# A change to a kernel

A Trainium2 kernel in raw Bass. Each change is traced through the code before it is run; then its result is given, and at the end why.

## The inputs

The reference program's inputs, by name, type and shape:

~~~text
x: float32 [4, 256, 256]
fside_BxSxS_0: float32 [4, 256, 256]
cond_512: float32 [4, 64]
L0_cond_w: float32 [256]
L0_cond_u: float32 [256]
L0_ffn_weight1: bfloat16 [704, 256]
L0_ffn_weight2: bfloat16 [704, 256]
L0_ffn_weight3: bfloat16 [256, 704]
L1_cond_w: float32 [256]
L1_cond_u: float32 [256]
L1_ffn_router_w: float32 [256, 8]
L1_ffn_gate_w: float32 [8, 256, 256]
L1_ffn_up_w: float32 [8, 256, 256]
L1_ffn_down_w: float32 [8, 256, 256]
L1_ffn_shared_gate_w: float32 [256, 256]
L1_ffn_shared_up_w: float32 [256, 256]
L1_ffn_shared_down_w: float32 [256, 256]
L2_cond_w: float32 [256]
L2_cond_u: float32 [256]
L2_ffn_w_gate: float32 [1024, 256]
L2_ffn_w_up: float32 [1024, 256]
L2_ffn_w_down: float32 [256, 1024]
L2_ffn_ln_weight: float32 [1024]
L3_cond_w: float32 [256]
L3_cond_u: float32 [256]
L3_ffn_ln1_w: float32 [256]
L3_ffn_ln2_w: float32 [256]
L3_ffn_wq: float32 [256, 2048]
L3_ffn_wk: float32 [256, 2048]
L3_ffn_wv: float32 [256, 2048]
L3_ffn_wo: float32 [2048, 256]
L3_ffn_gate_w: float32 [16, 256]
L3_ffn_eg_w: float32 [16, 176, 256]
L3_ffn_eu_w: float32 [16, 176, 256]
L3_ffn_ed_w: float32 [16, 256, 176]
L3_ffn_sg_w: float32 [352, 256]
L3_ffn_su_w: float32 [352, 256]
L3_ffn_sd_w: float32 [256, 352]
~~~

## The kernel

This version passes the check below. Parts that the changes do not touch are left out, as marked.

~~~python
import math
import struct
from contextlib import ExitStack
import concourse.bass as bass
from concourse import mybir
F32 = mybir.dt.float32
F32R = mybir.dt.float32r
BF16 = mybir.dt.bfloat16
ALU = mybir.AluOpType
ACT = mybir.ActivationFunctionType
AX = mybir.AxisListType
P = 128
BATCH, SEQ, D = 4, 256, 256
T = BATCH * SEQ
KD = D // P
W = 512
NCH = KD * T // W
LAYERS = 4
# ... lines 19 to 39 left out
COLSA, COLSB = 5 * D, 6 * D
class Kit:
    def __init__(self, nc):
        self.nc, self.numbers = nc, []
    def numbered(self, name):
        self.numbers.append(self.nc.alloc_semaphore(name=name))
# ... lines 46 to 51 stand in the diff
    k.X = sb("X", [P, KD, T], F32)
    k.XC = sb("XC", [P, KD, T], F32)
# ... lines 54 to 56 left out
def make_gain(nc, k, sb, sem):
    k.V = sb("V", [P, KD, T], F32)
# ... lines 59 to 78 left out
    k.g_done = sem("g_done")
ORDER = [0, 2, 1, 3]
def chunk(t, j):
    return halves(t)[:, bass.ds(j * W, W)]
# ... lines 83 to 92 left out
def gain_pool(pool, k, c):
    layer, j = gain_layer(c)
    if c >= 2:
        pool.wait_ge(k.g_done, c - 1)
    pool.wait_ge(k.capped, 2 + layer)
    pool.tensor_tensor(k.WV[:, c % 2], chunk(k.EUK[layer][:], j), chunk(k.V[:], j), ALU.mult).then_inc(k.g_w, 1)
def gain_den(pe, k, c, den):
    layer, j = gain_layer(c)
    slot = gain_slot(c)
    if c >= 1:
        pe.wait_ge(k.g_done, c)
# ... lines 104 to 107 left out
    pe.matmul(den[:], k.IDF[:], chunk(k.EUK[layer][:], j), start=False, stop=True).then_inc(k.g_sum, 1)
def gain_num(pe, k, c, num):
    slot = gain_slot(c)
# ... lines 111 to 123 left out
class GainVector:
    def __init__(self, v, k, c):
        self.v, self.k, self.c, self.slot = v, k, c, gain_slot(c)
        self.layer, self.j = gain_layer(c)
        self.at = 2 * (NCH * self.layer + self.j)
# ... lines 129 to 147 left out
    def add(self):
# ... lines 149 to 183 left out
def cond_scalar(act, k, s):
    for n in range(NCH):
        if s.res is not None:
            act.wait_ge(s.res, n + 1)
        sigmoid(act, k, s, n)
def sigmoid(act, k, s, n):
    if n >= 2:
        act.wait_ge(s.xc, n - 1)
    act.activation(s.SG[:, n % 2], chunk(k.X[:], ORDER[n]), ACT.Sigmoid).then_inc(s.sig, 1)
# ... lines 193 to 195 left out
def cond_vector(v, k, s, par, acc):
    def residual(n):
        j = ORDER[n]
        v.tensor_tensor(chunk(k.X[:], j), chunk(k.X[:], j), acc[j][:], ALU.add).then_inc(s.res, 1)
    residual(0)
    residual(1)
    for n, j in enumerate(ORDER):
        if n + 2 < NCH:
            residual(n + 2)
        v.wait_ge(s.sig, n + 1)
        conditioned(v, k, s, par, n)
def conditioned(v, k, s, par, n):
    j = ORDER[n]
    for b in range(2):
        at = slice(b * SEQ, (b + 1) * SEQ)
        gf = k.GF[:, 2 * (j % 2) + b:2 * (j % 2) + b + 1]
        mm = v.scalar_tensor_tensor(chunk(k.XC[:], j)[:, at], s.SG[:, n % 2, at], gf, chunk(k.GAIN[:, par], j)[:, at],
                                    ALU.mult, ALU.mult)
    mm.then_inc(s.xc, 1)
def low(v, k, s, XH, XL, n):
    v.wait_ge(s.xh, n + 1)
    v.tensor_tensor(chunk(XL[:], ORDER[n]), chunk(k.XC[:], ORDER[n]), chunk(XH[:], ORDER[n]).bitcast(F32),
                    ALU.subtract).then_inc(s.xl, 1)
class Cond:
    def __init__(self, name, sb, sem, residual, SG=None):
        self.SG = sb(f"SG_{name}", [P, 2, W], F32) if SG is None else SG
        self.res = sem(f"res_{name}") if residual else None
        self.sig = sem(f"sig_{name}")
        self.xc = sem(f"xc_{name}")
        self.xh = sem(f"xh_{name}")
        self.xl = sem(f"xl_{name}")
def layer0(nc, k, io):
# ... lines 228 to 231 left out
    RING = 4
    with ExitStack() as ctx:
        def sb(name, shape, dt):
            return ctx.enter_context(nc.sbuf_tensor(name, shape, dt))
        def sem(name):
            return k.numbered(name)
        banks = k.banks
# ... lines 239 to 271 left out
        XH = sb("XH0", [P, KD, T], F32R)
        XL = sb("XL0", [P, KD, T], F32R)
        S = sb("S0", [P, 2, W], F32)
        scal_d = nc.dram_tensor("block_max", (3 * NB,), BF16).ap()
        deq_d = nc.dram_tensor("block_scale", (3 * NB,), BF16).ap()
        cond = Cond("l0", sb, sem, residual=False)
        with nc.sbuf_tensor("STEP", [P, RING, COLSA], BF16) as STEP, nc.sbuf_tensor("MARK", [P, RING, COLSB], BF16) as MARK:
            pass
        H = sb("H0", [P, 4, W], F32)
# ... lines 281 to 290 left out
        block = ctx.enter_context(nc.Block())
        @block.sync
        def _(sp):
# ... lines 294 to 312 left out
        def _(pool):
# ... lines 314 to 335 left out
        def _(act):
# ... lines 337 to 351 left out
            def marks(part, n0, lo, hi):
                at, cols, _ = part
# ... lines 354 to 397 left out
        def _(v):
# ... lines 399 to 408 left out
            def scale(part):
                at, cols, _ = part
# ... lines 411 to 434 left out
            def steps(part, n0, lo, hi):
                at, cols, _ = part
# ... lines 437 to 535 left out
        def _(pe):
            pe.wait_ge(consts, 12)
            def sum_part(part, weight, of, first, last):
                _, cols, where = part
# ... lines 540 to 669 left out
    at = LOGITS1 + RANKS1 + START1
# ... lines 671 to 690 left out
    return 2 + 4 * m
def keep_tile(m):
    return 4 + 4 * m
def layer1(nc, k, io):
    NT = T // P
    with ExitStack() as ctx:
        def sb(name, shape, dt):
            return ctx.enter_context(nc.sbuf_tensor(name, shape, dt))
        def sem(name):
            return k.numbered(name)
        banks = k.banks
        acc = [banks[4 + j] for j in range(NCH)]
# ... lines 703 to 718 left out
        tiles = sb("tiles1", [P, E1], F32)
# ... lines 720 to 725 left out
        which = sb("which1", [P, TILES1], F32)
# ... lines 727 to 730 left out
        SS = sb("SS1", [P, 2, W], F32)
# ... lines 732 to 737 left out
        RAW = sb("RAW2", [P, KD * FF2], F32)
        xs_d = nc.dram_tensor("sorted_x", (TILES1 * P, D), F32).ap()
        ys_d = nc.dram_tensor("sorted_y", (TILES1 * P, D), F32).ap()
        cond = Cond("l1", sb, sem, residual=True, SG=SS)
        (r_in, ws_in, we_in, zeros, zeroed, made, consts, logits, turned, rt, sc, xtok, hot_sum, pos, scat, xt_turned, xt,
         s_up, s_silu, s_h, up, silu, h, h_turned, hf, down, y, acc_sum) = [sem(n + "_1") for n in """r_in ws_in we_in zeros zeroed made
            consts logits turned route score xtok hot_sum pos scat xt_turned xt s_up s_silu s_h up silu h h_turned hf down y
            acc_sum""".split()]
        (raw_in, absd, wmean, factor, rounded, tern) = [sem(n + "_1") for n in "raw_in absd wmean factor rounded tern".split()]
# ... lines 747 to 753 left out
        def each(t):
            return t.rearrange("p (t o) -> p t o", o=1).to_broadcast([P, NT, E1])
        def over_tokens(t):
            return t.rearrange("p (o e) -> p o e", o=1).to_broadcast([P, NT, E1])
        block = ctx.enter_context(nc.Block())
        @block.sync
        def _(sp):
            sp.dma_start(RW[:], io["l1_router"]).then_inc(r_in, 16)
            sp.wait_ge(made, 1)
            sp.dma_start(xs_d.rearrange("(j p) d -> p j d", p=P),
                         ZERO[:].rearrange("p (o d) -> p o d", o=1).to_broadcast([P, TILES1, D])).then_inc(zeroed, 16)
            sp.dma_start(WS[:], io["l1_experts"][0]).then_inc(ws_in, 16)
            sp.dma_start(WE[:].rearrange("p (e c) -> p e c", e=E1),
                         io["l1_experts"][1:].rearrange("e p c -> p e c")).then_inc(we_in, 16)
            sp.dma_start(RAW[:], io["l2_w"][:, 0]).then_inc(raw_in, 16)
# ... lines 769 to 775 left out
            for j in range(TILES1):
# ... lines 777 to 780 left out
                for m in range(1, 3):
                    if j == keep_tile(m - 1) - 2:
                        sp.wait_ge(tern, m)
                        sp.dma_start(RAW[:], io["l2_w"][:, m]).then_inc(raw_in, 16)
        @block.gpsimd
        def _(pool):
            pool.memset(ZERO[:], 0.0).then_inc(made, 1)
# ... lines 788 to 791 left out
            pool.memset(BEFORE[:], 1.0).then_inc(made, 1)
            pool.wait_ge(made, 2)
# ... lines 794 to 814 left out
        def _(act):
# ... lines 816 to 833 left out
            def product(j):
                act.wait_ge(h_turned, j + 1)
                if j >= 2:
                    act.wait_ge(down, j - 1)
                act.activation(HF[:, j % 2], banks[3][:, 0:F1], ACT.Copy).then_inc(hf, 1)
# ... lines 839 to 870 left out
        def _(v):
# ... lines 872 to 933 left out
        def _(pe):
# ... lines 935 to 1040 left out
            mm.then_inc(acc_sum, 1)
HALF2 = T // P // 2
# ... lines 1043 to 1048 stand in the diff
        def sem(name):
            return k.numbered(name)
        banks = k.banks
# ... lines 1052 to 1063 left out
        S = sb("S2", [P, 2, W], F32)
        H = sb("H2", [P, NT, FF2], F32)
# ... lines 1066 to 1077 left out
        cond = Cond("l2", sb, sem, residual=True, SG=S)
        (ln_in, made, turn, amx, sx, q32, qb, turnq, qt, gate_up, silu, hid, sq, lnd, hmx, post, root, hr, hq, turnh, ht,
         down, ot, turno) = [sem(n + "_2") for n in """ln_in made turn amx sx q32 qb turnq qt gate_up silu hid sq lnd hmx post
            root hr hq turnh ht down ot turno""".split()]
        token_banks = [(banks[0], banks[1]), (banks[5], banks[7])]
        def turnh_bank(u):
            return half_banks[5] if u < LATE2 else half_banks[u % 2]
        def down_bank(u):
            return (banks[7] if u < LATE2 else banks[2 + u % 2])[:, 0:D]
        LATE2 = NT - EARLY2
# ... lines 1088 to 1106 stand in the diff
                act.activation(QT[:, n].rearrange("p h t -> p (h t)"), half_banks[4 + 2 * n], ACT.Copy).then_inc(qt, 1)
            def gates(t):
# ... lines 1109 to 1114 left out
            def squares(t):
                act.wait_ge(hid, 2 * t + 2)
                if t >= 1:
                    act.wait_ge(sq, t)
                act.activation(SQ[:], H[:, t], ACT.Square, accum_out=ss[:, t:t + 1]).then_inc(sq, 1)
            def roots(n):
                act.wait_ge(made, 1)
                act.wait_ge(sq, parts[n].stop)
                act.activation(rt[:, parts[n]], ss[:, parts[n]], ACT.Sqrt, bias=EPS[:], scale=1.0 / FF2).then_inc(root, 1)
            def product_turned(u):
                act.wait_ge(turnh, u + 1)
                if u >= 2:
                    act.wait_ge(down, u - 1)
                act.activation(HT[:, u % 2], turnh_bank(u), ACT.Copy).then_inc(ht, 1)
            def out(u):
                act.wait_ge(down, u + 1)
                act.wait_ge(turno, u - 1)
                act.wait_ge(post, 6 * (1 + u // EARLY2))
                act.activation(OT[:, u % 2], down_bank(u), ACT.Copy, scale=i2[:, u:u + 1]).then_inc(ot, 1)
# ... lines 1134 to 1137 left out
            for t in range(1, EARLY2):
# ... lines 1139 to 1141 left out
                squares(t - 1)
            squares(EARLY2 - 1)
            roots(0)
            for u in range(LATE2):
                t = EARLY2 + u
                gates(t)
# ... lines 1148 to 1160 stand in the diff
                half = tokens(n)
                for b in range(2):
                    at = HALF2 * n + 2 * b
                    v.wait_ge(turn, 2 * n + b + 1)
                    v.tensor_reduce(AM[:, at:at + 2], token_banks[n][b][:].rearrange("p (t d) -> p t d", d=D), AX.X,
                                    ALU.max, apply_absolute_value=True).then_inc(amx, 1)
                v.wait_ge(amx, 2 * n + 2)
                v.tensor_scalar(AM[:, half], AM[:, half], 1e-5, None, ALU.max).then_inc(sx, 1)
                v.wait_ge(sx, 5 * n + 1)
                v.reciprocal(AR[:, half], AM[:, half]).then_inc(sx, 1)
                v.wait_ge(sx, 5 * n + 2)
                v.tensor_scalar(SX[:, half], AR[:, half], 127.0, None, ALU.mult).then_inc(sx, 1)
                v.wait_ge(sx, 5 * n + 3)
                for i in range(HALF2):
                    t = n * HALF2 + i
                    v.tensor_scalar(Q32[:, n, i * D:(i + 1) * D], token_banks[n][i // 2][:, (i % 2) * D:(i % 2 + 1) * D],
                                    SX[:, t:t + 1], ROUND, ALU.mult, ALU.add).then_inc(q32, 1)
# ... lines 1178 to 1180 left out
                v.tensor_scalar(KG[:, half], AM[:, half], KW[:, 0:1], 1.0 / 127.0, ALU.mult, ALU.mult).then_inc(sx, 1)
                v.tensor_scalar(KU[:, half], AM[:, half], KW[:, 1:2], 1.0 / 127.0, ALU.mult, ALU.mult).then_inc(sx, 1)
            def maxima(t):
                v.wait_ge(lnd, t + 1)
                v.tensor_reduce(mx[:, t:t + 1], H[:, t], AX.X, ALU.max, apply_absolute_value=True).then_inc(hmx, 1)
# ... lines 1186 to 1191 left out
            def factors(n):
                half = parts[n]
                v.wait_ge(root, n + 1)
                v.reciprocal(rstd[:, half], rt[:, half]).then_inc(post, 1)
                v.wait_ge(post, 6 * n + 1)
                v.wait_ge(hmx, parts[n].stop)
                v.tensor_tensor(m2[:, half], mx[:, half], rstd[:, half], ALU.mult).then_inc(post, 1)
                v.wait_ge(post, 6 * n + 2)
                v.tensor_scalar(m2[:, half], m2[:, half], 1e-5, None, ALU.max).then_inc(post, 1)
                v.wait_ge(post, 6 * n + 3)
                v.reciprocal(m2r[:, half], m2[:, half]).then_inc(post, 1)
                v.wait_ge(post, 6 * n + 4)
                v.scalar_tensor_tensor(s2[:, half], m2r[:, half], 127.0, rstd[:, half], ALU.mult, ALU.mult).then_inc(post, 1)
                v.tensor_scalar(i2[:, half], m2[:, half], KW[:, 2:3], 1.0 / 127.0, ALU.mult, ALU.mult).then_inc(post, 1)
                v.wait_ge(post, 6 * n + 6)
            def rounds(u):
                v.tensor_scalar(H[:, u], H[:, u], s2[:, u:u + 1], ROUND, ALU.mult, ALU.add).then_inc(hr, 1)
                v.wait_ge(hr, u + 1)
                if u >= 2:
                    v.wait_ge(turnh, u - 1)
                v.tensor_scalar(HQ[:, u % 2], H[:, u], ROUND + 127.0, ROUND, ALU.min, ALU.subtract).then_inc(hq, 1)
            def out(u):
                v.wait_ge(down, u + 1)
                v.tensor_scalar(OT[:, u % 2], down_bank(u), i2[:, u:u + 1], None, ALU.mult).then_inc(ot, 1)
# ... lines 1216 to 1228 left out
            rounds(LATE2)
            maxima(EARLY2)
            out(1)
            rounds(LATE2 + 1)
# ... lines 1233 to 1242 stand in the diff
                    t = n * HALF2 + i
                    for h in range(KD):
# ... lines 1245 to 1267 left out
            def turn_hidden(u):
                pe.wait_ge(hq, u + 1)
                if u == 1:
                    pe.wait_ge(ht, 1)
                if u >= LATE2 + 2:
                    pe.wait_ge(ht, u - 1)
                if u == LATE2:
                    pe.wait_ge(hid, 2 * NT)
                for c in range(CHUNKS2):
                    mm = pe.transpose(turnh_bank(u)[:, c * P:(c + 1) * P], HQ[:, u % 2, c * P:(c + 1) * P], k.IDB[:])
                mm.then_inc(turnh, 1)
            def product(u):
                pe.wait_ge(ht, u + 1)
                if u == 1:
                    pe.wait_ge(ot, 1)
                if u >= LATE2 + 2:
                    pe.wait_ge(ot, u - 1)
                for c in range(CHUNKS2):
                    mm = pe.matmul(down_bank(u), HT[:, u % 2, c * P:(c + 1) * P], WT[:, 2, c * D:(c + 1) * D],
                                   start=(c == 0), stop=(c == CHUNKS2 - 1))
                mm.then_inc(down, 1)
            def back(u):
                pe.wait_ge(ot, u + 1)
                for h in range(KD):
                    mm = pe.transpose(banks[4 + 2 * h + u // HALF2][:, (u % HALF2) * P:(u % HALF2 + 1) * P],
                                      OT[:, u % 2, h * P:(h + 1) * P], k.IDF[:])
                mm.then_inc(turno, 1)
# ... lines 1295 to 1302 left out
            for u in range(LATE2):
                gates(EARLY2 + u)
# ... lines 1305 to 1319 stand in the diff
        self.XH = sb("XH3", [P, KD, T], F32R)
        self.XL = sb("XL3", [P, KD, T], F32R)
# ... lines 1322 to 1325 left out
class Norm:
    def __init__(self, name, sem, k, tiles, col, sum_banks, spread_banks):
        self.k, self.t, self.col, self.sum_banks, self.spread_banks = k, tiles, col, sum_banks, spread_banks
        self.sq, self.sums, self.mean, self.root, self.rec, self.spread, self.xn, self.xh, self.xl = [
            sem(f"{n}_{name}") for n in "sq sums mean root rec spread xn xh xl".split()]
    def squares(self, act, n):
        for j in ORDER[2 * n:2 * n + 2]:
            act.activation(chunk(self.t.SQ[:], j), chunk(self.k.XC[:], j), ACT.Square).then_inc(self.sq, 1)
    def add_up(self, pe, n):
        pe.wait_ge(self.sq, 2 * n + 2)
        for t in range(4):
            at = (4 * n + t) * P
            for h in range(KD):
                mm = pe.matmul(self.sum_banks[n][:, t:t + 1], self.t.SQ[:, h, at:at + P], self.k.ONES[:, 0:1],
                               start=(h == 0), stop=(h == KD - 1))
        mm.then_inc(self.sums, 1)
    def means(self, v, n):
        t = slice(4 * n, 4 * n + 4)
        v.wait_ge(self.sums, n + 1)
        v.tensor_scalar(self.t.ms[:, t], self.sum_banks[n][:, 0:4], 1.0 / D, EPS3, ALU.mult, ALU.add).then_inc(self.mean, 1)
    def roots(self, act, n):
        t = slice(4 * n, 4 * n + 4)
        act.wait_ge(self.mean, n + 1)
        act.activation(self.t.rt[:, t], self.t.ms[:, t], ACT.Sqrt).then_inc(self.root, 1)
# ... lines 1350 to 1353 left out
    def spread_out(self, pe, n):
        pe.wait_ge(self.rec, n + 1)
        for t in range(4):
            mm = pe.matmul(self.spread_banks[n][:, t * P:(t + 1) * P],
                           self.t.rstd[:, 4 * n + t:4 * n + t + 1].to_broadcast([P, P]), self.k.IDF[:], start=True,
                           stop=True)
        mm.then_inc(self.spread, 1)
    def normalise(self, v, n):
        v.wait_ge(self.spread, n + 1)
        for j in ORDER[2 * n:2 * n + 2]:
            v.scalar_tensor_tensor(chunk(self.t.HN[:], j), chunk(self.k.XC[:], j),
                                   self.t.LN[:, self.col, j // 2:j // 2 + 1], self.spread_banks[n][:], ALU.mult,
                                   ALU.mult).then_inc(self.xn, 1)
    def high(self, act, n):
        for i in (2 * n, 2 * n + 1):
            act.wait_ge(self.xn, i + 1)
            j = ORDER[i]
            act.activation(chunk(self.t.XH[:], j), chunk(self.t.HN[:], j), ACT.Copy).then_inc(self.xh, 1)
    def low(self, v, n):
        for i in (2 * n, 2 * n + 1):
            v.wait_ge(self.xh, i + 1)
            j = ORDER[i]
            v.tensor_tensor(chunk(self.t.XL[:], j), chunk(self.t.HN[:], j), chunk(self.t.XH[:], j).bitcast(F32),
                            ALU.subtract).then_inc(self.xl, 1)
HALVES = [(g, h) for g in range(GROUPS - 2) for h in range(2)] + [(g, h) for h in range(2)
# ... lines 1379 to 1385 stand in the diff
SPLITS[NHALF - 4] = [None] * 3 + [(GROUPS - 1, 3)]
def steps_of(i):
    for step in PLANS.get(i, PLAN):
        kind, n = step[0], int(step[1:])
        if kind == "D":
            if i + 1 < NHALF:
# ... lines 1392 to 1407 left out
def bank_uses():
    ahead, last = {}, {}
    for kind, n, i in all_steps():
        bank = n % 2 if kind in "CO" else {"M": 0, "X": 1, "L": 0, "Z": 0}.get(kind)
        if bank is not None:
            ahead[kind, n, i] = last.get(bank)
# ... lines 1414 to 1431 stand in the diff
TAILS3 = 2 * PAIRS3 * TAIL3
UNITS3 = PAIRS3 + -(-TAILS3 // (2 * P))
# ... lines 1434 to 1439 left out
    at, end = c * P, min((c + 1) * P, TAILS3)
    while at < end:
        which, lo = divmod(at, TAIL3)
# ... lines 1443 to 1456 left out
class Packed:
    TWS = 3
    SLOTS = 3
    def __init__(self, nc, k, sb, sem, weights, routed_d, X, W3, raw_free, slot_free):
        self.k, self.weights, self.routed_d, self.X = k, weights, routed_d, X
        self.RAW, self.WH, self.WL = W3
        self.raw_free, self.slot_free = raw_free, slot_free
        self.TW = sb("TW_l4", [P, self.TWS, T], F32)
        self.S = sb("S_l4", [P, 2, W], F32)
        self.B = sb("B_l4", [P, 2, W], F32)
        self.H = sb("H_l4", [P, 2, W], F32)
        self.raw_in = [sem(f"raw_in{n}_l4") for n in range(self.SLOTS)]
# ... lines 1469 to 1481 left out
    def load_raw(self, sp, i):
        slot = i % self.SLOTS
# ... lines 1484 to 1488 left out
        if i < PAIRS3:
            sp.dma_start(up, self.weights[i][:, 0:4 * 3 * P].rearrange("p (o r) -> p o r", r=3 * P)[:, :, 0:2 * P]
                         ).then_inc(self.raw_in[slot], 16)
            sp.dma_start(self.RAW[slot][:, 2 * GC3:3 * GC3], self.weights[i][:, 12 * P:12 * P + 2 * D]).then_inc(
# ... lines 1493 to 1503 left out
    def load_tw(self, sp, w, cols=slice(0, T)):
        slot = w % self.TWS
# ... lines 1506 to 1511 left out
        for at, n, pair, which in parts:
# ... lines 1513 to 1523 left out
    def split_high(self, act, i, part):
# ... lines 1525 to 1530 left out
        slot = i % self.SLOTS
        act.activation(self.WH[slot][:, c], self.RAW[slot][:, c], ACT.Copy).then_inc(self.w_high, 1)
    def split_low(self, pool, i, part):
        pool.wait_ge(self.w_high, 3 * i + part + 1)
        c = slice(part * GC3, (part + 1) * GC3)
        slot = i % self.SLOTS
        pool.tensor_tensor(self.WL[slot][:, c], self.RAW[slot][:, c], self.WH[slot][:, c].bitcast(F32),
                           ALU.subtract).then_inc(self.w_low, 1)
    def up_pair(self, pe, q):
# ... lines 1540 to 1545 left out
        high, low = self.X
        for o in range(2):
            passes = [(h, w, x) for h in range(KD) for w, x in ((self.WH, high), (self.WH, low), (self.WL, high))]
# ... lines 1549 to 1553 left out
    def down_pair(self, pe, q):
# ... lines 1555 to 1559 left out
        for m in range(KD):
            passes = ((self.WH, self.HH), (self.WH, self.HL), (self.WL, self.HH))
# ... lines 1562 to 1567 left out
    def product(self, v, q):
        rows = STEPS3[q][3]
        v.wait_ge(self.silu, q + 1)
        v.wait_ge(self.upped, q + 1)
        if q >= 2:
            v.wait_ge(self.h_high, q - 1)
            v.wait_ge(self.h_low, q - 1)
        v.tensor_tensor(self.H[0:rows, q % 2], self.S[0:rows, q % 2], self.B[0:rows, q % 2],
                        ALU.mult).then_inc(self.hidden, 1)
    def weigh(self, v, q):
        i, f, n, rows = STEPS3[q]
        w = weights_of(i, f)
        if w == 0:
            v.wait_ge(self.tw_one, 1)
# ... lines 1582 to 1586 left out
        v.tensor_tensor(self.B[0:rows, q % 2], self.k.banks[2 * ((q + 1) % 2) + 1][0:rows],
                        self.TW[0:rows, w % self.TWS, n * W:(n + 1) * W], ALU.mult).then_inc(self.upped, 1)
# ... lines 1589 to 1594 left out
    def high(self, act, q):
        rows = STEPS3[q][3]
        act.wait_ge(self.hidden, q + 1)
        if q >= 4:
            act.wait_ge(self.down, q - 3)
        act.activation(self.HH[0:rows, q % 4], self.H[0:rows, q % 2], ACT.Copy).then_inc(self.h_high, 1)
    def gpsimd(self, pool):
        def low(q):
            rows = STEPS3[q][3]
            pool.wait_ge(self.h_high, q + 1)
            pool.tensor_tensor(self.HL[0:rows, q % 4], self.H[0:rows, q % 2], self.HH[0:rows, q % 4].bitcast(F32),
                               ALU.subtract).then_inc(self.h_low, 1)
        for q in range(len(STEPS3)):
            if q >= 1:
                low(q - 1)
# ... lines 1610 to 1616 stand in the diff
            return ctx.enter_context(nc.sbuf_tensor(name, shape, dt))
        def sem(name):
            return ctx.enter_context(nc.semaphore(name))
        banks = k.banks
# ... lines 1621 to 1631 stand in the diff
        mx = sb("mx3", [P, 2, 2], F32)
        nm = sb("nm3", [P, 2, 2], F32)
        rs = sb("rs3", [P, 2, 2], F32)
        rr = sb("rr3", [P, 2, 2], F32)
        AH = sb("AH3", [P, 2, T], F32R)
        AL = sb("AL3", [P, 2, T], F32R)
# ... lines 1638 to 1642 left out
        TOP = sb("TOP4", [P, NT, 8], F32)
        REP = sb("REP4", [P, NT, EXPERTS3], F32)
# ... lines 1645 to 1651 stand in the diff
         pt, av, ah, al, wo, added) = [sem(n + "_3") for n in """ln_in mask w_high w_low proj evac0 evac1 scores
            rowmax negmax expd recd normed turned pt av ah al wo added""".split()]
        r_in, logits, rt, ex_, cw_turned, rows, sent, owned, summed, stored = [
            sem(n + "_4") for n in ("r_in", "logits", "route", "exps", "turned", "rows", "sent", "owned", "summed", "stored")]
# ... lines 1656 to 1667 stand in the diff
            return slice((i % 2) * W, (i % 2 + 1) * W)
        def target(i, c):
            if c in (2, 3):
                t = 4 * (i % 2) + 2 * (c - 2)
                return V[:, t:t + 2].rearrange("p t d -> p (t d)")
            return (Q if c % 4 == 0 else K)[:, c // 4, here(i)]
# ... lines 1674 to 1679 left out
                    eng.wait_ge(scores, 4 * (i - 1))
            do(target(i, c), banks[c % 2][:]).then_inc(evac[c % 2], 1)
# ... lines 1682 to 1693 stand in the diff
            ex.load_raw(sp, 1)
            for n in range(2):
                sp.wait_ge(rows, n + 1)
                half = slice(n * W, (n + 1) * W)
                sp.dma_start(routed_d[0:EXPERTS3, half], ROWW[:, half]).then_inc(sent, 16)
                sp.wait_ge(sent, 32 + 16 * n)
                ex.load_tw(sp, 1, half)
                if n == 0:
                    ex.load_raw(sp, 2)
            ex.load_rest(sp)
            for n, j in enumerate(ORDER):
                sp.wait_ge(summed, n + 1)
                sp.dma_start(io["out"][:, j * W:(j + 1) * W], chunk(k.X[:], j)).then_inc(stored, 16)
            sp.wait_ge(stored, 16 * NCH)
# ... lines 1708 to 1727 stand in the diff
        def split_high(act, g, m):
            act.wait_ge(raw_in[g % 2], 16 * (g // 2 + 1))
            if g >= 2:
                before = HALVES.index((g - 2, 1))
                if m < 3:
                    act.wait_ge(proj, 6 * (before + 1))
# ... lines 1734 to 1740 stand in the diff
                if c % 2 == 0:
                    evacuate(act, i, c, lambda out, in_: act.activation(out, in_, ACT.Copy))
# ... lines 1743 to 1745 left out
                act.activation(PR[:, t], LG[:, t], ACT.Exp).then_inc(ex_, 1)
# ... lines 1747 to 1762 stand in the diff
                q = 4 * at + n
                if kind == "C":
                    evacuated(at, n)
# ... lines 1766 to 1774 left out
                if kind == "T":
# ... lines 1776 to 1778 left out
                    act.activation(PT[:, s], banks[4 + s][:, 0:3 * P], ACT.Copy).then_inc(pt, 1)
                if kind == "A":
# ... lines 1781 to 1783 left out
                    c = (at % 2) * W + s * SEQ
                    act.activation(AH[:, n // 2, c:c + SEQ], banks[6 + s][:, 0:SEQ], ACT.Copy).then_inc(ah, 1)
                if kind == "Q":
                    act.wait_ge(added, 2 * (NHALF - 2))
# ... lines 1788 to 1793 stand in the diff
                if kind == "L":
# ... lines 1795 to 1797 left out
                if kind == "V":
                    ex.silu_of(act, 0)
            act.wait_ge(added, 2 * NHALF)
            normb.squares(act, 1)
            act.wait_ge(scores, 4 * NHALF)
# ... lines 1803 to 1807 left out
            for q in range(2, len(STEPS3)):
# ... lines 1809 to 1812 left out
                ex.silu_of(act, q)
                if q >= 3:
                    ex.high(act, q - 1)
                if q in SPLIT3:
                    ex.split_high(act, *SPLIT3[q])
# ... lines 1818 to 1837 stand in the diff
                return t.rearrange("p (t o) -> p t o", o=1).to_broadcast([P, 4, EXPERTS3])
            def logits_read(n):
# ... lines 1840 to 1842 left out
                v.tensor_reduce(neg[:, t], lg, AX.X, ALU.max).then_inc(rt, 1)
                v.wait_ge(rt, at + 1)
                v.tensor_tensor(LG[:, t], lg, each(neg[:, t]), ALU.subtract).then_inc(rt, 1)
            def routed(n):
                at, t = ROUTE * n, slice(4 * n, 4 * n + 4)
                v.wait_ge(ex_, n + 1)
                v.tensor_reduce(tot[:, t], PR[:, t], AX.X, ALU.add).then_inc(rt, 1)
# ... lines 1850 to 1864 left out
                v.tensor_reduce(tot[:, t], CW[:, t], AX.X, ALU.add).then_inc(rt, 1)
# ... lines 1866 to 1869 left out
            for kind, n, at in all_steps()[6:]:
# ... lines 1871 to 1893 left out
                if kind == "A":
                    v.wait_ge(ah, q + 1)
                    c = (at % 2) * W + s * SEQ
                    v.tensor_tensor(AL[:, n // 2, c:c + SEQ], banks[6 + s][:, 0:SEQ],
                                    AH[:, n // 2, c:c + SEQ].bitcast(F32), ALU.subtract).then_inc(al, 1)
                if kind == "O":
                    j = 2 * n + HALVES[at][1]
                    v.wait_ge(wo, 2 * at + n + 1)
                    v.tensor_tensor(chunk(k.XC[:], j), chunk(k.XC[:], j), banks[n][:], ALU.add).then_inc(added, 1)
                if kind == "M":
# ... lines 1904 to 1909 stand in the diff
                    normb.low(v, 0)
# ... lines 1911 to 1914 left out
                if kind == "V":
# ... lines 1916 to 1923 left out
            def own(n):
                j = ORDER[n]
                v.tensor_tensor(chunk(k.X[:], j), chunk(k.X[:], j), chunk(k.XC[:], j), ALU.add).then_inc(owned, 1)
# ... lines 1927 to 1936 left out
            ex.product(v, len(STEPS3) - 1)
            v.wait_ge(owned, NCH)
            for n, j in enumerate(ORDER):
                v.wait_ge(ex.down, len(STEPS3) - 1 + n // 2)
# ... lines 1941 to 1948 stand in the diff
                kind, n, i = USED_BEFORE[key]
# ... lines 1950 to 1961 left out
            def project(i, c):
                g, half = HALVES[i]
                slot = g % 2
                if c == 0 and half == 0:
                    pe.wait_ge(w_low, 4 * g + 3)
                if c == 0 and i < 2:
                    pe.wait_ge(norm.xl, 2 * (i + 1))
                bank_free(("C", c, i))
                out = banks[c % 2]
                passes = [(h, x, w) for h in range(KD) for x, w in ((XH, WH), (XL, WH), (XH, WL))]
                if c in (2, 3):
                    for a in range(2):
                        t = 4 * half + 2 * (c - 2) + a
# ... lines 1975 to 1985 stand in the diff
                g, half = HALVES[i]
                if half == 0:
                    pe.wait_ge(w_low, 4 * (g + 1))
                pe.wait_ge(al, 4 * (i + 1))
                bank_free(("O", m, i))
# ... lines 1991 to 1997 stand in the diff
                pe.wait_ge(normb.xn, 2 * (n + 1))
# ... lines 1999 to 2005 left out
            def turn_weights(n):
                pe.wait_ge(rt, ROUTE * (n + 1))
# ... lines 2008 to 2018 stand in the diff
                q = 4 * at + n
                if kind == "C":
                    project(at, n)
# ... lines 2022 to 2038 left out
                if kind == "A":
# ... lines 2040 to 2044 left out
                    t, d = 4 * (at % 2) + 2 * s, slice(n // 2 * HD, (n // 2 + 1) * HD)
                    pe.matmul(out[:, 0:SEQ], V[:, t, d], PT[:, s, 0:SEQ], start=True, stop=False)
                    pe.matmul(out[:, P:SEQ], V[:, t + 1, d], PT[:, s, SEQ:3 * P],
                              start=False, stop=True).then_inc(av, 1)
                if kind == "O":
                    output(at, n)
# ... lines 2051 to 2056 stand in the diff
                if kind == "L":
                    bank_free((kind, n, at))
# ... lines 2059 to 2062 left out
                if kind == "U":
                    pe.wait_ge(rowmax, 8 * NHALF)
# ... lines 2065 to 2067 left out
            pe.wait_ge(added, 2 * NHALF)
# ... lines 2069 to 2083 left out
            for q in range(len(STEPS3) - LAG, len(STEPS3)):
                ex.down_pair(pe, q)
def build(nc, io):
    with ExitStack() as kept:
        k = Kit(nc)
        make_kept(nc, k, lambda name, shape, dt: kept.enter_context(nc.sbuf_tensor(name, shape, dt)))
# ... lines 2090 to 2102 stand in the diff
    from concourse.bass_utils import run_bass_kernel_spmd
    a = {name: np.asarray(x) for name, x in inputs.items()}
# ... lines 2105 to 2109 left out
    def flat(x):
        return x.reshape(P, -1)
    def vector(x):
        return x.reshape(-1, P).T
# ... lines 2114 to 2152 left out
    io = {name: nc.dram_tensor(name, x.shape, mybir.dt.from_np(x.dtype), kind="ExternalInput").ap()
          for name, x in host.items()}
    io["out"] = nc.dram_tensor("out", (P, KD * T), F32, kind="ExternalOutput").ap()
# ... lines 2156 to 2159 left out
~~~

## The check

Each version is built for the chip and then run in the instruction-level simulator with its race detector on. The run must end, and the outputs must be finite and agree with the reference within bounds. A version can fail by a data race, a semaphore race, a deadlock, NaN or inf, wrong values, a read of memory that it has not written, or a refusal by the build. The simulator fills memory that was never written with NaN and refuses most reads of bytes that still belong to an earlier tile. The race detector takes semaphore waits and drains, with what follows from them, as order. Queue order serves between TensorE's matmuls and transposes, except in the row-tile case below; on another engine it does not order a compute instruction's write after an earlier compute instruction's read, whatever the distance. It also counts as data races, when nothing orders them, two engines on one PSUM bank and 32-partition quadrant, reads included; two matmuls from different row tiles of one tiling mode into one bank and quadrant; and two Pool instructions in which different Q7 cores both read or both write the same 16 partitions, the cores being counted from each operand's start partition. A wait on an engine's compute instruction covers its earlier compute instructions. Most reads of SBUF or PSUM bytes last written under another tensor's name are refused, padding included.

## Change 1, to the kernel above

~~~diff
--- before.py
+++ after.py
@@ -46,6 +46,7 @@
         return self.numbers[-1]
     def clear(self):
         self.nc.clear_and_free_semaphores(self.numbers)
+        self.numbers = []
 def halves(ap):
     return ap.rearrange("p h t -> p (h t)")
 def make_kept(nc, k, sb):
@@ -1043,6 +1044,7 @@
 EARLY2 = 6
 def layer2(nc, k, io):
     NT = T // P
+    k.clear()
     with ExitStack() as ctx:
         def sb(name, shape, dt):
             return ctx.enter_context(nc.sbuf_tensor(name, shape, dt))
@@ -1088,19 +1090,17 @@
         parts = [slice(0, EARLY2), slice(EARLY2, NT)]
         def tokens(n):
             return slice(n * HALF2, (n + 1) * HALF2)
-        block = ctx.enter_context(nc.Block())
-        @block.sync
-        def _(sp):
+        k.cond3 = Cond("l3", sb, sem, residual=True)
+        k.turno2 = turno
+        def sync(sp):
             sp.dma_start(LNW[:], io["l2_ln"].to_broadcast([P, FF2])).then_inc(ln_in, 16)
-        @block.gpsimd
-        def _(pool):
+        def gpsimd(pool):
             pool.memset(EPS[:], 1e-6).then_inc(made, 1)
             pool.wait_ge(ln_in, 16)
             for t in range(NT):
                 pool.wait_ge(sq, t + 1)
                 pool.tensor_tensor(H[:, t], H[:, t], LNW[:], ALU.mult).then_inc(lnd, 1)
-        @block.scalar
-        def _(act):
+        def scalar(act):
             cond_scalar(act, k, cond)
             def turned_back(n):
                 act.wait_ge(turnq, n + 1)
@@ -1148,13 +1148,11 @@
                 product_turned(u)
                 squares(t)
             roots(1)
-            for u in range(LATE2, NT):
+            for u in (LATE2, LATE2 + 1):
                 product_turned(u)
-                if u > LATE2:
-                    out(u - 1)
-            out(NT - 1)
-        @block.vector
-        def _(v):
+                out(u)
+            return product_turned, out
+        def vector(v):
             cond_vector(v, k, cond, 0, [banks[4 + j] for j in range(NCH)])
             rest = PIECES[FIRST_PIECE2:]
             for n in range(2):
@@ -1233,10 +1231,8 @@
             gain_pieces_done(v, k, rest[3:4])
             maxima(EARLY2 + 1)
             factors(1)
-            for u in range(LATE2 + 2, NT):
-                rounds(u)
-        @block.tensor
-        def _(pe):
+            return rounds
+        def tensor(pe):
             for n in range(2):
                 pe.wait_ge(cond.xc, 2 * (n + 1))
                 for i in range(HALF2):
@@ -1305,15 +1301,20 @@
                 turn_hidden(u)
             for u in range(LATE2):
                 product(u)
-            for u in range(LATE2, NT + 2):
-                if u < NT:
-                    turn_hidden(u)
-                if LATE2 + 1 <= u <= NT:
-                    product(u - 1)
-                back(u - 2)
+            turn_hidden(LATE2)
+            back(0)
+            turn_hidden(LATE2 + 1)
+            product(LATE2)
+            back(1)
+            product(LATE2 + 1)
+            back(2)
+            back(3)
+            return turn_hidden, product, back
+        return sync, gpsimd, scalar, vector, tensor
 HEADS, HD = 16, 128
 GROUPS = HEADS // 2
 GCOL = 512
+BEYOND3 = 7168
 EPS3 = 1e-6
 class NormTiles:
     def __init__(self, sb):
@@ -1379,7 +1380,8 @@
                                                                    for g in (GROUPS - 2, GROUPS - 1)]
 NHALF = len(HALVES)
 PLAN = "H0 S0 S1 H1 O0 N0 O1 S2 D0 H2 T0 N1 S3 N2 D1 T1 N3 D2 A0 T2 A1 T3 D3 A2 D4 A3 D5 H3".split()
-PLANS = {NHALF - 2: """H0 S0 S1 O0 N0 O1 S2 D0 Q0 H1 T0 N1 S3 N2 D1 M0 T1 N3 D2 A0 R0 T2 A1 T3 D3 A2 H2 D4 X0 A3 D5""".split(),
+PLANS = {0: "S0 S1 B0 H0 S2 N0 H1 N1 T0 H2 T1 S3 D0 N2 D1 N3 D2 A0 T2 A1 T3 D3 A2 D4 A3 D5 H3".split(),
+         NHALF - 2: """H0 S0 S1 O0 N0 O1 S2 D0 Q0 H1 T0 N1 S3 N2 D1 M0 T1 N3 D2 A0 R0 T2 A1 T3 D3 A2 H2 D4 X0 A3 D5""".split(),
          NHALF - 1: """S0 O0 S1 H0 O1 N0 L0 N1 S2 T0 S3 H1 T1 A0 N2 A1 N3 Y0 H2 U0 T2 T3 A2 Z0 A3 V0 W0 W1""".split()}
 SPLITS = {2 * g - 2: [(g, m) for m in range(4)] for g in range(1, GROUPS - 1)}
 SPLITS[NHALF - 5] = [(GROUPS - 1, m) for m in range(3)]
@@ -1414,18 +1416,6 @@
             last[bank] = (kind, n, i)
     return ahead
 USED_BEFORE = bank_uses()
-def layer3_cond(nc, k):
-    with ExitStack() as ctx:
-        cond = Cond("l3", lambda n, s, d: ctx.enter_context(nc.sbuf_tensor(n, s, d)),
-                    lambda n: ctx.enter_context(nc.semaphore(n)), residual=True)
-        k.clear()
-        block = ctx.enter_context(nc.Block())
-        @block.scalar
-        def _(act):
-            cond_scalar(act, k, cond)
-        @block.vector
-        def _(v):
-            cond_vector(v, k, cond, 1, [k.banks[4 + j] for j in range(NCH)])
 EXPERTS3, INTER, TOP3 = 16, 176, 6
 PAIRS3 = 1 + EXPERTS3 // 2
 HEAD3, TAIL3 = 64, INTER - 128
@@ -1610,7 +1600,7 @@
             if q in SPLIT3:
                 self.split_low(pool, *SPLIT3[q])
         low(len(STEPS3) - 1)
-def layer3(nc, k, io):
+def layer3(nc, k, io, ahead):
     scale = float(HD) ** -0.5
     with ExitStack() as ctx:
         def sb(name, shape, dt):
@@ -1621,11 +1611,9 @@
         NT = T // P
         tiles = NormTiles(sb)
         XH, XL, HN = tiles.XH, tiles.XL, tiles.HN
-        RAW = sb("RAW3", [P, 2, 4 * GCOL], F32)
-        WH = sb("WH3", [P, 2, 4 * GCOL], F32R)
-        WL = sb("WL3", [P, 2, 4 * GCOL], F32R)
+        MASK = sb("MASK3", [P, 2 * P], F32)
+        slot1 = [sb("RAW3_1", [P, 4 * GCOL], F32), sb("WH3_1", [P, 4 * GCOL], F32R), sb("WL3_1", [P, 4 * GCOL], F32R)]
         V = sb("V3", [P, T // P, 2 * HD], F32)
-        MASK = sb("MASK3", [P, 2 * P], F32)
         EX = sb("EX3", [P, 2, 3 * P], F32)
         PN = sb("PN3", [P, 2, 3 * P], F32)
         PT = sb("PT3", [P, 2, 3 * P], F32)
@@ -1645,7 +1633,7 @@
         CW = sb("CW4", [P, NT, EXPERTS3], F32)
         ROWW = sb("ROWW4", [EXPERTS3, T], F32)
         routed_d = nc.dram_tensor("routed4", (EXPERTS3 + 1, T), F32).ap()
-        norm = Norm("l3a", sem, k, tiles, 0, (banks[0], banks[7]), (banks[1], banks[6]))
+        norm = Norm("l3a", sem, k, tiles, 0, (banks[4], banks[5]), (banks[6], banks[7]))
         normb = Norm("l3b", sem, k, tiles, 1, (banks[0], banks[5]), (banks[1], banks[7]))
         raw_in = [sem("raw_in0_3"), sem("raw_in1_3")]
         (ln_in, mask, w_high, w_low, proj, evac0, evac1, scores, rowmax, negmax, expd, recd, normed, turned,
@@ -1656,12 +1644,18 @@
         def flat(t):
             return t[:].rearrange("p a t -> p (a t)")
         ex = Packed(nc, k, sb, sem, io["l3_experts"], routed_d, (XH, XL),
-                    ([RAW[:, 0], RAW[:, 1], flat(V)], [WH[:, 0], WH[:, 1], flat(AH)], [WL[:, 0], WL[:, 1], flat(AL)]),
+                    ([None, slot1[0], flat(V)], [None, slot1[1], flat(AH)], [None, slot1[2], flat(AL)]),
                     [(w_low, 4 * (GROUPS - 1)), (w_low, 4 * GROUPS), (av, 4 * NHALF)],
                     [(proj, 6 * (NHALF - 1)), (proj, 6 * NHALF), (wo, 2 * NHALF)])
         with nc.sbuf_tensor("Q3", [P, 2, T], F32) as Q, nc.sbuf_tensor("K3", [P, 2, T], F32) as K:
             pass
         ex.HH, ex.HL = sb("HH_l4", [P, 4, W], F32R), sb("HL_l4", [P, 4, W], F32R)
+        sb("beyond", [P, BEYOND3], F32)
+        slot0 = [sb("RAW3_0", [P, 4 * GCOL], F32), sb("WH3_0", [P, 4 * GCOL], F32R), sb("WL3_0", [P, 4 * GCOL], F32R)]
+        RAW, WH, WL = [(slot0[i], slot1[i]) for i in range(3)]
+        ex.RAW[0], ex.WH[0], ex.WL[0] = slot0
+        cond = k.cond3
+        ahead_sync, ahead_gpsimd, ahead_scalar, ahead_vector, ahead_tensor = ahead
         evac = (evac0, evac1)
         ROUTE, ROUTE_BANK = 18, (banks[0], banks[5])
         def here(i):
@@ -1682,12 +1676,15 @@
         block = ctx.enter_context(nc.Block())
         @block.sync
         def _(sp):
+            ahead_sync(sp)
+            sp.dma_start(RAW[0][:], io["l3_attn"][0]).then_inc(raw_in[0], 16)
+            sp.wait_ge(cond.xc, 2)
             sp.dma_start(tiles.LN[:], io["l3_ln"]).then_inc(ln_in, 16)
-            for g in range(2):
-                sp.dma_start(RAW[:, g], io["l3_attn"][g]).then_inc(raw_in[g], 16)
+            sp.wait_ge(cond.xc, NCH)
+            sp.dma_start(RAW[1][:], io["l3_attn"][1]).then_inc(raw_in[1], 16)
             for g in range(2, GROUPS):
                 sp.wait_ge(w_low, 4 * (g - 1))
-                sp.dma_start(RAW[:, g % 2], io["l3_attn"][g]).then_inc(raw_in[g % 2], 16)
+                sp.dma_start(RAW[g % 2][:], io["l3_attn"][g]).then_inc(raw_in[g % 2], 16)
             sp.dma_start(RW[:], io["l3_router"]).then_inc(r_in, 16)
             sp.dma_start(routed_d[EXPERTS3:].rearrange("o (a b) -> (o a) b", b=P), k.ONES[0:T // P]).then_inc(sent, 16)
             ex.load_raw(sp, 0)
@@ -1708,20 +1705,23 @@
         def split_low(pool, g, m):
             pool.wait_ge(w_high, 4 * g + m + 1)
             c = slice(m * GCOL, (m + 1) * GCOL)
-            pool.tensor_tensor(WL[:, g % 2, c], RAW[:, g % 2, c], WH[:, g % 2, c].bitcast(F32),
+            pool.tensor_tensor(WL[g % 2][:, c], RAW[g % 2][:, c], WH[g % 2][:, c].bitcast(F32),
                                ALU.subtract).then_inc(w_low, 1)
         @block.gpsimd
         def _(pool):
+            ahead_gpsimd(pool)
+            for m in range(4):
+                split_low(pool, 0, m)
+            pool.wait_ge(cond.xc, 2)
             pool.memset(MASK[:], 0.0).then_inc(mask, 1)
             pool.wait_ge(mask, 1)
             pool.affine_select(out=MASK[:], in_=MASK[:], compare_op=ALU.is_ge, fill=NEG,
                                base=P, pattern=[[-1, 2 * P]], channel_multiplier=1).then_inc(mask, 1)
-            for m in range(4):
-                split_low(pool, 0, m)
-            pool.memset(ex.TW[:, 0], 1.0).then_inc(ex.tw_one, 1)
             for kind, n, at in all_steps():
                 if kind == "H":
                     split_low(pool, at, n)
+                    if (n, at) == (0, 1):
+                        pool.memset(ex.TW[:, 0], 1.0).then_inc(ex.tw_one, 1)
                 if kind == "E":
                     ex.split_low(pool, at, n)
             ex.gpsimd(pool)
@@ -1734,7 +1734,7 @@
                 else:
                     act.wait_ge(wo, 2 * (before + 1))
             c = slice(m * GCOL, (m + 1) * GCOL)
-            act.activation(WH[:, g % 2, c], RAW[:, g % 2, c], ACT.Copy).then_inc(w_high, 1)
+            act.activation(WH[g % 2][:, c], RAW[g % 2][:, c], ACT.Copy).then_inc(w_high, 1)
         @block.scalar
         def _(act):
             def evacuated(i, c):
@@ -1747,16 +1747,32 @@
             def row_weights(n):
                 act.wait_ge(cw_turned, n + 1)
                 act.activation(ROWW[:, n * W:(n + 1) * W], ROUTE_BANK[n][0:EXPERTS3], ACT.Copy).then_inc(rows, 1)
-            for n in range(2):
-                norm.squares(act, n)
+            product_turned, out = ahead_scalar(act)
             for m in range(4):
                 split_high(act, 0, m)
             for n in range(2):
-                norm.roots(act, n)
+                act.wait_ge(cond.res, n + 1)
+                sigmoid(act, k, cond, n)
+            product_turned(4)
+            product_turned(5)
+            out(4)
+            act.wait_ge(cond.xc, 2)
+            norm.squares(act, 0)
+            product_turned(6)
+            out(5)
+            product_turned(7)
+            out(6)
+            norm.roots(act, 0)
+            out(7)
             norm.high(act, 0)
+            for n in (2, 3):
+                act.wait_ge(cond.res, n + 1)
+                sigmoid(act, k, cond, n)
             evacuated(0, 0)
-            norm.high(act, 1)
+            act.wait_ge(cond.xc, NCH)
+            norm.squares(act, 1)
             evacuated(0, 2)
+            norm.roots(act, 1)
             evacuated(0, 4)
             for kind, n, at in all_steps()[6:]:
                 s = n % 2
@@ -1788,6 +1804,8 @@
                     normb.squares(act, 0)
                 if kind == "R":
                     normb.roots(act, 0)
+                if kind == "B":
+                    norm.high(act, 1)
                 if kind == "X":
                     act.wait_ge(proj, 6 * (NHALF - 2))
                     normb.high(act, 0)
@@ -1818,20 +1836,39 @@
             ex.high(act, len(STEPS3) - 1)
         @block.vector
         def _(v):
-            v.wait_ge(ln_in, 16)
+            rounds = ahead_vector(v)
             def evacuated(i, c):
                 if c % 2 == 1:
                     evacuate(v, i, c, lambda out, in_: v.tensor_copy(out, in_))
+            def residual(n):
+                j = ORDER[n]
+                v.wait_ge(k.turno2, 4 + 4 * (n // 2))
+                v.tensor_tensor(chunk(k.X[:], j), chunk(k.X[:], j), banks[4 + j][:], ALU.add).then_inc(cond.res, 1)
+            def with_gain(n):
+                v.wait_ge(cond.sig, n + 1)
+                v.wait_ge(k.g_done, LAYERS * NCH)
+                conditioned(v, k, cond, 1, n)
+            residual(0)
+            residual(1)
+            rounds(4)
+            rounds(5)
+            with_gain(0)
+            with_gain(1)
+            rounds(6)
+            rounds(7)
             norm.means(v, 0)
             norm.factors(v, 0)
-            norm.means(v, 1)
+            v.wait_ge(ln_in, 16)
             norm.normalise(v, 0)
             norm.low(v, 0)
+            residual(2)
+            residual(3)
+            evacuated(0, 1)
+            with_gain(2)
+            with_gain(3)
+            evacuated(0, 3)
+            norm.means(v, 1)
             norm.factors(v, 1)
-            evacuated(0, 1)
-            norm.normalise(v, 1)
-            norm.low(v, 1)
-            evacuated(0, 3)
             evacuated(0, 5)
             v.wait_ge(mask, 2)
             def each(t):
@@ -1904,6 +1941,9 @@
                     normb.means(v, 0)
                 if kind == "R":
                     normb.factors(v, 0)
+                if kind == "B":
+                    norm.normalise(v, 1)
+                    norm.low(v, 1)
                 if kind == "X":
                     v.wait_ge(proj, 6 * (NHALF - 2))
                     normb.normalise(v, 0)
@@ -1941,8 +1981,7 @@
                 v.tensor_tensor(chunk(k.X[:], j), chunk(k.X[:], j), banks[4 + j][:], ALU.add).then_inc(summed, 1)
         @block.tensor
         def _(pe):
-            for n in range(2):
-                norm.add_up(pe, n)
+            turn_hidden, product, back = ahead_tensor(pe)
             def bank_free(key):
                 if USED_BEFORE.get(key) is None:
                     return
@@ -1975,11 +2014,11 @@
                         for p, (h, x, w) in enumerate(passes):
                             at = 2 * GCOL + h * 2 * HD
                             mm = pe.matmul(out[:, a * 2 * HD:(a + 1) * 2 * HD], x[:, h, t * P:(t + 1) * P],
-                                           w[:, slot, at:at + 2 * HD], start=(p == 0), stop=(p == len(passes) - 1))
+                                           w[slot][:, at:at + 2 * HD], start=(p == 0), stop=(p == len(passes) - 1))
                 else:
                     for p, (h, x, w) in enumerate(passes):
                         at = (c % 4) * GCOL + (h * 2 + c // 4) * HD
-                        mm = pe.matmul(out[:], w[:, slot, at:at + HD], x[:, h, half * W:(half + 1) * W],
+                        mm = pe.matmul(out[:], w[slot][:, at:at + HD], x[:, h, half * W:(half + 1) * W],
                                        start=(p == 0), stop=(p == len(passes) - 1))
                 mm.then_inc(proj, 1)
             def output(i, m):
@@ -1991,7 +2030,7 @@
                 for head in range(2):
                     for p, (w, x) in enumerate(((WH, AH), (WH, AL), (WL, AH))):
                         at = 3 * GCOL + head * D + m * P
-                        mm = pe.matmul(banks[m][:], w[:, g % 2, at:at + P], x[:, head, here(i)],
+                        mm = pe.matmul(banks[m][:], w[g % 2][:, at:at + P], x[:, head, here(i)],
                                        start=(head == 0 and p == 0), stop=(head == 1 and p == 2))
                 mm.then_inc(wo, 1)
             def logits_of(n):
@@ -2008,11 +2047,24 @@
                 for t in range(4):
                     mm = pe.transpose(ROUTE_BANK[n][0:EXPERTS3, t * P:(t + 1) * P], CW[:, 4 * n + t], k.IDF[:])
                 mm.then_inc(cw_turned, 1)
+            turn_hidden(4)
+            turn_hidden(5)
+            product(4)
+            turn_hidden(6)
+            product(5)
+            back(4)
+            norm.add_up(pe, 0)
+            turn_hidden(7)
+            product(6)
+            back(5)
+            product(7)
+            back(6)
             norm.spread_out(pe, 0)
-            project(0, 0)
-            project(0, 1)
-            norm.spread_out(pe, 1)
-            for c in range(2, 6):
+            back(7)
+            for c in range(4):
+                project(0, c)
+            norm.add_up(pe, 1)
+            for c in range(4, 6):
                 project(0, c)
             for kind, n, at in all_steps()[6:]:
                 s = n % 2
@@ -2051,6 +2103,8 @@
                 if kind == "M":
                     bank_free((kind, n, at))
                     normb.add_up(pe, 0)
+                if kind == "B":
+                    norm.spread_out(pe, 1)
                 if kind == "X":
                     bank_free((kind, n, at))
                     normb.spread_out(pe, 0)
@@ -2090,13 +2144,12 @@
         k.banks = [kept.enter_context(nc.psum_tensor(f"bank{i}", [P, W], F32)) for i in range(8)]
         with ExitStack() as ctx:
             make_gain(nc, k, lambda name, shape, dt: ctx.enter_context(nc.sbuf_tensor(name, shape, dt)),
-                      lambda name: ctx.enter_context(nc.semaphore(name)))
+                      lambda name: kept.enter_context(nc.semaphore(name)))
             layer0(nc, k, io)
             make_ternary(nc, k, lambda name, shape, dt: ctx.enter_context(nc.sbuf_tensor(name, shape, dt)))
             layer1(nc, k, io)
-            layer2(nc, k, io)
-            layer3_cond(nc, k)
-        layer3(nc, k, io)
+            ahead = layer2(nc, k, io)
+        layer3(nc, k, io, ahead)
 def kernel(**inputs):
     import numpy as np
     import concourse.bacc as bacc
~~~

### Trace

1. The hunks in order.
 - `clear` empties `numbers`.
 - `layer2` calls `k.clear()` on entry, drops its own `Block`, makes `k.cond3` and `k.turno2`, and returns five functions. Its ACT, DVE and PE tails are cut at u = 4.
 - `BEYOND3` is added, and `PLANS[0]` with a new kind B.
 - `layer3_cond` is removed.
 - `layer3` splits RAW/WH/WL into slot 0 (past `beyond`) and slot 1, moves MASK, and moves the first norm to banks 4/5 and 6/7.
 - The SP, Pool, ACT, DVE and PE preludes interleave layer 2's tail, cond3 and norm.
 - The weight indexing becomes `w[slot][:, ...]`.
 - The gain semaphores move to `kept`.

2. Semaphores. Could a freed semaphore still be waited on? `k.clear()` runs before layer 2 allocates, so the list holds only earlier layers' names, whose blocks have ended. Layer 2 and cond3 then append to the empty list, and nothing clears them while layer 3 waits on `turno2` or `cond.xc`. `k.g_done`, waited on in layer 3, now lives in `kept`. Closed.

3. Tail of layer 2, with LATE2 = 2. PE issues turn 2, back 0, turn 3, product 2, back 1, product 3, back 2, back 3. ACT issues turned 2, out 2, turned 3, out 3. `out(2)` waits `down` 3 and `turno` 1; product 2 and back 0 supply them. product 3 waits `ht` 4, which ACT gives after out 2. back 2 and back 3 wait `ot` 3 and 4. No cycle.

4. `ot` is incremented by DVE (`out(1)`) and ACT (`out(2)`). Could ACT's increment meet back 1's wait for 2? DVE's `rounds(LATE2 + 1)` follows `out(1)`, and turn 3 waits `hq` 4. PE issues product 2 after turn 3, and `out(2)` waits for product 2. So `out(1)` is complete first, and the value is unambiguous.

5. Residuals. `residual(0)` and `(1)` wait `turno` 4. back 0 to 3 write `banks[4 + 2*h + u//HALF2]`, that is banks 4 and 6, and ORDER's first two are j = 0 and 2, the same banks. `residual(2)` and `(3)` wait 8, after banks 5 and 7. The accumulators match.

6. Interleaving in layer 3.
 - PE: turn 4 (`hq` 5, `ht` 3), turn 5, product 4 (`ht` 5, `ot` 3), turn 6 (`hq` 7).
 - `rounds(6)` on DVE follows `with_gain(0)` and `(1)`, which need `sig` 1 and 2. ACT gives those before `product_turned(4)`, once `res` is 1 and 2. No cycle.
 - back 4 needs `ot` 5 from `out(4)`. `add_up(0)` needs `sq` 2; ACT squares after `xc` 2 and before turned 6.
 - turn 7 needs `hq` 8, and `rounds(7)` needs `turnh` 6, long done.
 - product 6 needs `ht` 7; `out(5)` needs `down` 6; turned 7 needs `turnh` 8. `out(6)` needs `down` 7, `turno` 5 and `post` 12, the last from `factors(1)` in the prefix.
 - `roots(0)` needs `mean` 1, which needs `sums` 1, already issued. `spread_out(0)` needs `rec` 1. back 7 needs `ot` 8: `out(7)` waits `down` 8 and `turno` 6, both earlier on PE.

7. Second half of the prelude. DVE: `low(0)`, residuals 2 and 3, `evacuated(0, 1)`, gains 2 and 3. `project(0, 0)` and `(0, 1)` need `w_low` 3 and `xl` 2, both available. ACT's `sigmoid(2)` and `(3)` need `xc` 1 and 2. ACT then evacuates chunk 0, waits `xc` 4, squares, and evacuates chunk 2. `add_up(1)` follows `project(0, 3)` and needs `sq` 4. `roots(1)` waits `mean` 2, which DVE gives after chunk 3. Everything advances; PE's later chunks 4 and 5 need only banks 0 and 1 freed.

8. PSUM banks. The Trainium skill's PSUM page says two engines on one bank and quadrant collide, reads included.
 - Does `add_up(0)` in bank 4 meet DVE's residual read? `sq` 2 follows `xc` 2, which follows residuals 0 and 1. Bank 6 for the spread follows too.
 - Banks 5 and 7 are reused only after `xc` 4 (`add_up(1)`) or `rec` 2 (spread 1).
 - Layer 2's late down outputs use banks 2 and 3; back 7's `ot` 8 covers ACT's reads before any score matmul.
 - The late hidden transposes use `half_banks[u % 2]`; product 7's `ht` 8 covers ACT's reads before `project(0, 0)`.

9. SBUF reuse.
 - RAW3_0 is loaded while layer 2 runs; WH3_0 and WL3_0 are written before cond3 ends. They must lie above layer 2's top and SG_l3, and `beyond` adds 7168 * 4 = 28672 bytes beneath them. Layer 2's full size is left out, so the margin cannot be formed.
 - Slot 1's load waits `xc` NCH. MASK and LN wait `xc` 2, which implies `g_done` 16.
 - XH and XL, allocated first, fall at the start of the gain region, where V comes first; V is dead after `g_done` 16. GAIN stays live until `xc` 4, while SQ, HN, XH and XL are half written before that. Where GAIN lies is in lines left out, as is the rest of the region. EUK, with tensors of 8192 bytes each, would cover part of those tiles if it follows V.

10. Space. X and XC 16384, tiles 32768, slots 49152, MASK 1024, V 8192, EX/PN/PT 9216, AH/AL 16384, TW 12288, S/B/H 12288, HH/HL 16384, ROWW 4096, `beyond` 28672: 206848 bytes. The Trainium skill's SBUF page gives about 208 KiB. That leaves about 6,000 for the small tensors: identities and ones about 1.3 KiB, and router tiles of some 512 bytes each. It appears to fit, though the total is not fully printed.

11. TW[:, 0] memset moves after `split_low(1, 0)`. That waits `w_high` 5, after ACT's evacuation of chunk 4, which needs PE past back 7. Layer 2's tensors are dead by then. Closed.

12. `PLANS[0]`. B0 runs `spread_out(1)`, `normalise(1)`, `low(1)` and `high(1)` before D0, whose projection waits `xl` 4. ACT's and DVE's B order agrees. H0 to H3, D0 to D5, S, N, T and A all appear. O is absent for half 0, which has no earlier half.

13. S2 now stands before N0, where the other plans have it after. Could the exp of S2 overwrite EX slot 0, or its sum, before N0 reads it? The guarding waits are in lines left out on ACT and DVE. With a wait on `normed` it closes, and no cycle arises, since DVE's maxima for S2 do not need that exp. This stays open as a possibility, not a finding.

14. Operands. Slot handles are sliced `[slot][:, c]`, giving the same two-dimensional shapes as before. `ex.RAW[0]` is filled in the same list that Packed keeps, before any use. Legal.

15. Forecast: no fault follows from the printed lines. The riskiest new access is the early write of slot 0 and the tiles over layer 2 and gain memory, closed by `beyond` and by the `cond.xc` waits. The main alternative is a data race there or at S2/N0.

Verdict before the run: it passes the check (chance of passing: 66 in 100).

### Result

The version failed with a semaphore race.

~~~text
SemaphoreRace: SP (I-2590) increments semaphore 117:ln_in_2 from 0 to 16 but is not ordered after Pool (I-2586), which cleared it: on hardware the increment may land before that and be discarded.
~~~

## Trying a fix

The message says that SP raises `ln_in_2`, number 117, from 0 to 16 without being ordered after the Pool instruction that cleared that number. Change 1 calls `k.clear()` on entry to `layer2`, before its semaphores are allocated, so `ln_in_2` likely takes a number just freed. SP's first DMA, now issued by `ahead_sync(sp)`, waits for nothing: Pool's clear follows layer 1's Block, but nothing printed holds SP until that clear is done. In the kernel above, the clear stood in `layer3_cond` before a Block, whose end lay between it and layer 3's allocations. Step 2 checked only waits on freed names, not first increments. A repair can join all engines after the clear. Doing so inside `clear` covers every layer 2, cond3 and layer 3 name.

~~~diff
--- before.py
+++ after.py
@@ -48,4 +48,8 @@
         self.nc.clear_and_free_semaphores(self.numbers)
         self.numbers = []
+        with self.nc.Block() as block:
+            @block.gpsimd
+            def _(pool):
+                pass
 def halves(ap):
     return ap.rearrange("p h t -> p (h t)")
~~~

The short Block ends after Pool's clear and before any reused number is touched, so its end should order SP, ACT, DVE and PE after the clear, as the end of `layer3_cond`'s Block did. It takes no tensor space and no number from the kernel's lists, and layer 2's tail still runs inside layer 3's Block. An empty body might be refused. Larger risks are faults hidden so far: the unprinted margin under `beyond`, GAIN's place, and S2 before N0. Chance of passing: 66 in 100.

The patched version deadlocked.

~~~text
DeadlockException: Deadlock detected!
simulate(): machine quiescent with 52 timeline(s) still parked — deadlock:
  core 0 I-10045: parked on DeviceAcquire { device: Engine { engine: DVE, component: WAIT_STAGE }, role: OTHER, parts: DeviceParts { mask: 65535, mode: 0 } }
  core 0 I-10046: parked on DeviceAcquire { device: Engine { engine: DVE, component: WAIT_STAGE }, role: OTHER, parts: DeviceParts { mask: 65535, mode: 0 } }
  core 0 I-2614: parked on SemWait { wait: SyncWait { sync_type: semaphore, id: 169, ant_name: Some("w_low_3"), wait_mode: sem_ge_imm, wait_value: Some(8), wait_reg: None }, receive_overhead_ns: 0 }
  core 0 I-2806: parked on SemWait { wait: SyncWait { sync_type: semaphore, id: 168, ant_name: Some("w_high_3"), wait_mode: sem_ge_imm, wait_value: Some(6), wait_reg: None }, receive_overhead_ns: 35 }
[cut]
~~~

### A second try, on top of the first

The first fault is gone: SP's `ln_in_2` no longer races, and the run reaches layer 3's plan, where a fault hidden before shows. SP waits for `w_low_3` 8. Pool waits for `w_high_3` 6, `split_low` of group 1, m = 1. ACT has thus given 5: it passed B0 and H0 of `PLANS[0]`, and stands before H1, at S2. `split_high` of group 1 has only the `raw_in` wait, already met for m = 0. The message shows DVE instructions behind an occupied wait stage; the rest is cut. `PLANS[0]` alone puts S2 before N0. Likely an unprinted wait of S2 on PE or DVE needs N0's `normed`, while DVE reaches N0 only after S2's maxima, so the engines wait in a circle. Step 13 denied that cycle. N0 must come first; N1 already precedes S3.

~~~diff
--- before.py
+++ after.py
@@ -1385,5 +1385,5 @@
 NHALF = len(HALVES)
 PLAN = "H0 S0 S1 H1 O0 N0 O1 S2 D0 H2 T0 N1 S3 N2 D1 T1 N3 D2 A0 T2 A1 T3 D3 A2 D4 A3 D5 H3".split()
-PLANS = {0: "S0 S1 B0 H0 S2 N0 H1 N1 T0 H2 T1 S3 D0 N2 D1 N3 D2 A0 T2 A1 T3 D3 A2 D4 A3 D5 H3".split(),
+PLANS = {0: "S0 S1 B0 H0 N0 S2 H1 N1 T0 H2 T1 S3 D0 N2 D1 N3 D2 A0 T2 A1 T3 D3 A2 D4 A3 D5 H3".split(),
          NHALF - 2: """H0 S0 S1 O0 N0 O1 S2 D0 Q0 H1 T0 N1 S3 N2 D1 M0 T1 N3 D2 A0 R0 T2 A1 T3 D3 A2 H2 D4 X0 A3 D5""".split(),
          NHALF - 1: """S0 O0 S1 H0 O1 N0 L0 N1 S2 T0 S3 H1 T1 A0 N2 A1 N3 Y0 H2 U0 T2 T3 A2 Z0 A3 V0 W0 W1""".split()}
~~~

With N0 before S2 on every engine, DVE can give N0's `normed` before anything of S2 asks for it, as in the other plans. Every step still appears once, B0 still precedes D0, and no tensor or count changes. T1 before S3 remains an order that no other plan has, and its waits are not printed. Races over slot 0 and the gain region may still show, since the run stopped before its end. Chance of passing: 64 in 100.

The patched version passed the check.

The run confirms both patches together: the Block removed the semaphore race, and moving N0 ahead of S2 removed the deadlock. It was not run on a chip. Which unprinted wait closed the circle stays a guess at left-out lines. The Block cures the first fault by putting its end between the clear and every later use of a freed number.

## Why change 1 failed

The rule that decides the race, from the message, is that an increment must be ordered after the clear of its semaphore. Before the change, the late clear in `layer3_cond` was followed by a whole block, whose end stood between it and layer 3's names. In the failing version only the start of a block stood there, and by the message that gave no such order.

The runs showed a second fault, a deadlock in `PLANS[0]`. Engines take their steps in plan order, so a step must not stand before one whose result it needs, if the same engine has to give that result. The run bears out that N0 must precede S2; the wait that asks for it is in left-out lines. The other plans kept that order.

A chip would be harmed by the race: the Trainium skill's architecture overview says engines synchronize only through semaphores, and the message says the increment may be discarded. `pool.wait_ge(ln_in, 16)` could then never pass (not run).

The trace in hindsight. Step 2 went wrong. It asked "Could a freed semaphore still be waited on?" and closed on the old names' blocks having ended. It never asked who receives the freed numbers, or what orders the new owner's first increment after the clear. It took a clear for something done once written, though it is an instruction on one engine's queue.

Step 13 saw S2 before N0 and asked first whether data would be overwritten. It then ruled out a cycle from DVE's maxima and one supposed wait, with the guarding lines unprinted; the second run deadlocked, and the patched version, with N0 first, passed. Step 15 then ranked memory reuse as the main risk and named only a data race as the alternative, leaving out semaphore reuse and a deadlock. The counts in steps 3, 6 and 10 recount correctly.

To carry over. When a change moves a semaphore clear-and-free ahead of new allocations, take each engine's first increment of a possibly reused number and find what orders it after the clearing instruction. When it also reorders a step plan, take each pair of steps whose order is new and read, from the waits on every engine, whether the step that now stands first needs a result of the other. A new order is a place to look and not yet a fault: T1 before S3 is new too, and the patched version passed with it.
